# A change to a kernel

A Trainium2 kernel in Tile for eight cores. Each change is traced through the code before it is run; then its result is given, and at the end why.

## The inputs

From the reference program:

~~~python
kernel_name = 'mk_seq_postln_d1_jaxref_r8_f42381'
~~~

The reference program's inputs, by name, type and shape, before any split over the cores:

~~~text
L0_attn_hidden_states: bfloat16 [4, 512, 512]
L0_attn_wq: bfloat16 [512, 512]
L0_attn_bq: bfloat16 [512]
L0_attn_wk: bfloat16 [512, 512]
L0_attn_bk: bfloat16 [512]
L0_attn_wv: bfloat16 [512, 512]
L0_attn_bv: bfloat16 [512]
L0_attn_wl: bfloat16 [512, 512]
L0_attn_bl: bfloat16 [512]
L0_ffn_w1: bfloat16 [1376, 512]
L0_ffn_w2: bfloat16 [1376, 512]
L0_ffn_w3: bfloat16 [512, 1376]
~~~

## The kernel

This version passes the check below.

~~~python
import numpy as np
from concourse import mybir
from concourse.masks import make_identity
bf = mybir.dt.bfloat16
f32 = mybir.dt.float32
i16 = mybir.dt.int16
A = mybir.AluOpType
F = mybir.ActivationFunctionType
X = mybir.AxisListType.X
NF4 = np.array([-1.0, -0.6961928009986877, -0.5250730514526367, -0.39491748809814453,
                -0.28444138169288635, -0.18477343022823334, -0.09105003625154495, 0.0,
                0.07958029955625534, 0.16093020141124725, 0.24611230194568634,
                0.33791524171829224, 0.44070982933044434, 0.5626170039176941,
                0.7229568362236023, 1.0], dtype=np.float32)
BOUNDS = (NF4[:-1] + NF4[1:]) * np.float32(0.5)
KEY = 32767.0
GROUPS = [list(range(8))]
def _bf16(v):
    u = np.array(v, np.float32).view(np.uint32)
    u = (u + 0x7FFF + ((u >> 16) & 1)) & 0xFFFF0000
    return float(u.astype(np.uint32).view(np.float32))
def _steps():
    out = [None] * 15
    at = 0.0
    for k in range(7, 15):
        d = _bf16(float(NF4[k + 1]) - at)
        at += d
        out[k] = (float(BOUNDS[k]) * KEY, A.is_gt, d)
    at = 0.0
    for k in range(6, -1, -1):
        d = _bf16(float(NF4[k]) - at)
        at += d
        out[k] = (float(BOUNDS[k]) * KEY, A.is_le, d)
    return out
def input_shard_spec():
    a = ("core_a", "core_b", "hbm")
    return {
        "L0_attn_hidden_states": (("core_a", "core_b"), "hbm", None),
        "L0_ffn_w1": (None, a),
        "L0_ffn_w2": (None, a),
        "L0_ffn_w3": (a, None),
    }
def kernel(tc, ins, outs):
    nc = tc.nc
    V, S, P, T = nc.vector, nc.scalar, nc.gpsimd, nc.tensor
    x = ins["L0_attn_hidden_states"].rearrange("a s c -> (a s) c")
    w1, w2, w3 = ins["L0_ffn_w1"], ins["L0_ffn_w2"], ins["L0_ffn_w3"]
    out = outs[0].rearrange("a s c -> (a s) c")
    with tc.sbuf_pool(name="cst", bufs=1) as cst, tc.sbuf_pool(name="wk", bufs=2) as wk, \
            tc.sbuf_pool(name="stp", bufs=4) as stp, \
            tc.psum_pool(name="pd", bufs=3) as pd, tc.psum_pool(name="pq", bufs=1) as pq, \
            tc.psum_pool(name="ps", bufs=1) as ps:
        wa = cst.tile([128, 11, 2, 64], bf, name="wa")
        wb = cst.tile([128, 768], bf, name="wb")
        P.memset(wa[96:128, 10], 0.0)
        P.memset(wb[32:64, 640:768], 0.0)
        P.memset(wb[96:128, 640:768], 0.0)
        for i, w in enumerate((w1, w2)):
            nc.sync.dma_start(out=wa[:, 0:10, i, :], in_=w[0:1280, :].rearrange("(t p) c -> p t c", p=128))
            nc.scalar.dma_start(out=wa[0:96, 10, i, :], in_=w[1280:1376, :])
        w3f = w3.rearrange("d h -> (d h)").rearrange("(r f) -> r f", f=2752)
        nc.scalar.dma_start(out=wb[0:32, :], in_=w3f[:, 0:768])
        nc.scalar.dma_start(out=wb[32:64, 0:640], in_=w3f[:, 768:1408])
        nc.scalar.dma_start(out=wb[64:96, :], in_=w3f[:, 1344:2112])
        nc.scalar.dma_start(out=wb[96:128, 0:640], in_=w3f[:, 2112:2752])
        xT = cst.tile([128, 4, 256], bf, name="xT")
        nc.sync.dma_start_transpose(xT[:], x)
        xTp = cst.tile([128, 4, 2, 4, 32], bf, name="xTp")
        for n in range(4):
            P.tensor_copy(xTp[:, n], xT[:, n, :].rearrange("p (t j c) -> p t c j", t=2, c=4))
        wqkvT = []
        for n in ("q", "k", "v"):
            t = cst.tile([128, 4, 512], bf, name=f"w{n}T")
            nc.sync.dma_start_transpose(t[:], ins[f"L0_attn_w{n}"][:, :])
            wqkvT.append(t)
        xtok = cst.tile([128, 2, 512], bf, name="xtok")
        nc.sync.dma_start(out=xtok[:], in_=x.rearrange("(t p) c -> p t c", p=128))
        bias = cst.tile([128, 3, 512], bf, name="bias")
        P.memset(bias[:], 0.0)
        for i, n in enumerate(("q", "k", "v")):
            nc.sync.dma_start(out=bias[0:1, i, :], in_=ins[f"L0_attn_b{n}"].rearrange("(a n) -> a n", a=1))
        ident = cst.tile([128, 128], bf, name="ident")
        make_identity(nc, ident[:])
        one0 = cst.tile([128, 128], bf, name="one0")
        P.memset(one0[:], 0.0)
        P.memset(one0[0:1, :], 1.0)
        epsn = cst.tile([128, 2], f32, name="epsn")
        P.memset(epsn[:, 0:1], 1e-5)
        P.memset(epsn[:, 1:2], -0.5)
        qk = []
        for t in range(2):
            pair = []
            for n in range(2):
                z = cst.tile([128, 16, 32, 2], bf, name=f"qk{t}{n}")
                P.memset(z[:], 0.0)
                pair.append(z)
            qk.append(pair)
        v2 = []
        for t in range(2):
            z = cst.tile([128, 32, 18], bf, name=f"v2{t}")
            P.memset(z[:], 1.0)
            v2.append(z)
        steps = _steps()
        def keys(w, nblk, name):
            am = cst.tile([128, nblk], f32, name=f"am{name}")
            V.tensor_reduce(am[:], w, axis=X, op=A.max, apply_absolute_value=True)
            rc = cst.tile([128, nblk], f32, name=f"rc{name}")
            V.tensor_scalar(rc[:], am[:], 1.2e-38, None, op0=A.max)
            V.reciprocal(rc[:], rc[:])
            key = cst.tile([128, nblk, 64], i16, name=f"key{name}")
            V.scalar_tensor_tensor(key[:], w, KEY, rc[:].unsqueeze(2).broadcast_to([128, nblk, 64]),
                                   op0=A.mult, op1=A.mult)
            return am, key
        def dequant(w, nblk, name, banks):
            am, key = keys(w, nblk, name)
            kf = key[:].rearrange("p b c -> p (b c)")
            acc = [pd.tile([128, 512], f32, name=f"acc{name}{i}", tag="pd") for i in range(len(banks))]
            for n, (th, op, d) in enumerate(steps):
                s = stp.tile([128, nblk * 64], bf, name="step" + name)
                V.tensor_scalar(s[:], kf, th, d, op0=op, op1=A.mult)
                for i, (lo, hi) in enumerate(banks):
                    T.matmul(acc[i][:, 0:(hi - lo)], lhsT=ident[:], rhs=s[:, lo:hi], start=(n == 0), stop=(n == 14))
            dq = cst.tile([128, nblk, 64], bf, name=f"dq{name}")
            for i, (lo, hi) in enumerate(banks):
                b0, b1 = lo // 64, hi // 64
                V.tensor_tensor(out=dq[:, b0:b1, :], in0=acc[i][:, 0:(hi - lo)].rearrange("p (b c) -> p b c", c=64),
                                in1=am[:, b0:b1].unsqueeze(2).broadcast_to([128, b1 - b0, 64]), op=A.mult)
            return dq
        W12 = cst.tile([128, 8, 1376], bf, name="W12")
        W3T = cst.tile([128, 8, 11, 64], bf, name="W3T")
        dqa = dequant(wa[:].rearrange("p t w c -> p (t w) c"), 22, "a", [(0, 512), (512, 1024), (1024, 1408)])
        m12 = cst.tile([128, 1376], bf, name="m12")
        for c0, c1 in ((0, 4), (4, 8), (8, 11)):
            pt = pd.tile([128, 512], bf, name="pta", tag="pd")
            h0, h1 = 128 * c0, min(128 * c1, 1376)
            for t in range(c0, c1):
                k = 128 if t < 10 else 96
                T.transpose(pt[:, (t - c0) * 128:(t - c0) * 128 + k],
                            dqa[0:k, 2 * t:2 * t + 2, :].rearrange("p w c -> p (w c)"), ident[0:k, 0:k])
            S.copy(m12[:, h0:h1], pt[:, 0:h1 - h0])
        with tc.collective(replica_groups=GROUPS, shared_outs=[W12[:]], sems=1) as cc:
            inc = cc.remote_dma_broadcast_einops(W12[:], m12[:], remote_sem=cc.sems[0], repeat="R p f -> S p R f")
            cc.wait_inc(cc.sems[0], inc, acquire=[W12[:]])
        dqb = dequant(wb[:].rearrange("p (b c) -> p b c", c=64), 12, "b", [(0, 512), (512, 768)])
        db = dqb[:].rearrange("p b c -> p (b c)")
        m3 = cst.tile([128, 11, 64], bf, name="m3")
        P.memset(m3[96:128, 10, :], 0.0)
        m3v = m3[:].rearrange("p t (r b) -> p t b r", b=2)
        for b in range(2):
            pt = pd.tile([128, 512], bf, name="ptb", tag="pd")
            for xx in range(6):
                lo = xx * 128 + 32 * b
                m = min(128, 768 - lo)
                T.transpose(pt[0:m, xx * 64:(xx + 1) * 64], db[64 * b:64 * b + 64, lo:lo + m],
                            ident[64 * b:64 * b + 64, 64 * b:64 * b + 64])
            if b == 1:
                T.transpose(pt[96:128, 384:448], db[64:128, 0:32], ident[64:128, 64:128])
            pv = pt[:, 0:384].rearrange("p (x a r) -> p x a r", a=2, r=32)
            if b == 0:
                S.copy(m3v[:, 0:6, 0, :], pv[:, :, 0, :])
            else:
                S.copy(m3v[:, 0:5, 1, :], pv[:, 0:5, 0, :])
                S.copy(m3v[0:96, 5, 1, :], pv[0:96, 5, 0, :])
                S.copy(m3v[96:128, 5, 1, :], pt[96:128, 416:448])
            S.copy(m3v[:, 6:10, b, :], pv[:, 0:4, 1, :])
            S.copy(m3v[0:96, 10, b, :], pv[0:96, 4, 1, :])
        with tc.collective(replica_groups=GROUPS, shared_outs=[W3T[:]], sems=1) as cc:
            inc = cc.remote_dma_broadcast_einops(W3T[:].rearrange("p r t d -> p r (t d)"),
                                                 m3[:].rearrange("p t d -> p (t d)"),
                                                 remote_sem=cc.sems[0], repeat="R p f -> S p R f")
            cc.wait_inc(cc.sems[0], inc, acquire=[W3T[:]])
        x1s = []
        x1T = cst.tile([128, 8, 256], bf, name="x1T")
        def layernorm(r, o):
            st = wk.tile([128, 6], f32, name="st")
            V.bn_stats(st[:], r)
            mv = wk.tile([128, 2], f32, name="mv")
            V.bn_aggr(mv[:], st[:])
            rs = wk.tile([128, 1], f32, name="rs")
            P.tensor_tensor(out=rs[:], in0=mv[:, 1:2], in1=epsn[:, 0:1], op=A.add)
            P.tensor_tensor(out=rs[:], in0=rs[:], in1=epsn[:, 1:2], op=A.pow)
            V.tensor_scalar(o, r, mv[:, 0:1], rs[:], op0=A.subtract, op1=A.mult)
        for t in range(2):
            tok = slice(128 * t, 128 * t + 128)
            nat = xT[:, :, tok]
            prm = xTp[:, :, t].rearrange("p n c j -> p n (c j)")
            sc = []
            for n in range(3):
                pp = pq.tile([128, 512], f32, name="pqkv", tag="pq")
                for c in range(4):
                    T.matmul(pp[:], lhsT=nat[:, c] if n < 2 else prm[:, c], rhs=wqkvT[n][:, c, :],
                             start=(c == 0), stop=False)
                T.matmul(pp[:], lhsT=one0[:], rhs=bias[:, n, :], start=False, stop=True)
                if n < 2:
                    S.copy(qk[t][n][:, :, 0:16, :].rearrange("p a d b -> p a b d"),
                           pp[:].rearrange("p (a b d) -> p a b d", a=16, b=2))
                    z = wk.tile([128, 32, 32], bf, name=f"qkT{n}")
                    V.transpose(z[:].rearrange("p j h -> p (j h)").bitcast(f32).rearrange("p (j a) -> p a j", a=16),
                                qk[t][n][:].rearrange("p a d b -> p (a d b)").bitcast(f32).rearrange("p (a d) -> p a d", a=16))
                    sc.append(z)
                else:
                    vt = wk.tile([128, 512], bf, name="vt")
                    S.copy(vt[:], pp[:])
                    V.transpose(v2[t][:].rearrange("p j d -> p (j d)").bitcast(f32).rearrange("p (j d) -> p d j", d=9)[:, 0:8, :],
                                vt[:].bitcast(f32).rearrange("p (t d) -> p d t", d=8))
            qT, kT = sc
            big = ps.tile([128, 4, 512], f32, name="big", tag="ps")
            for m in range(8):
                for c in range(4):
                    for g in range(4):
                        gs = slice(32 * g, 32 * g + 32)
                        T.matmul(big[32 * c:32 * c + 32, g, 32 * m:32 * m + 32], lhsT=qT[gs, 4 * m + c, :],
                                 rhs=kT[gs, 4 * m + c, :], start=True, stop=True)
            sv = big[:, :, 0:256].rearrange("p g (m t) -> p g m t", t=32)
            mx = wk.tile([128, 4, 8], f32, name="mx")
            V.tensor_reduce(mx[:], sv, axis=X, op=A.max)
            df = wk.tile([128, 32, 32], f32, name="df")
            V.tensor_tensor(out=df[:].rearrange("p (g m) t -> p g m t", g=4), in0=sv,
                            in1=mx[:].unsqueeze(3).broadcast_to([128, 4, 8, 32]), op=A.subtract)
            pr = wk.tile([128, 16, 32, 2], bf, name="pr")
            S.activation(pr[:].rearrange("p a t b -> p a b t"), df[:].rearrange("p (a b) t -> p a b t", b=2),
                         F.Exp, scale=0.25)
            pT = wk.tile([128, 16, 32, 2], bf, name="pT")
            V.transpose(pT[:].rearrange("p a t b -> p (a t b)").bitcast(f32),
                        pr[:].rearrange("p a t b -> p (a t b)").bitcast(f32))
            for g in range(4):
                for m in range(8):
                    for c in range(4):
                        cs = slice(32 * c, 32 * c + 32)
                        j = 8 * g + m
                        T.matmul(big[32 * g:32 * g + 32, c, 256 + 17 * m:256 + 17 * m + 17], lhsT=pT[cs, j // 2, :, j % 2],
                                 rhs=v2[t][cs, j, 0:17], start=True, stop=True)
            cv = big[:, :, 256:392].rearrange("p c (m d) -> p c m d", d=17)
            rc = wk.tile([128, 4, 8], f32, name="rcs")
            V.reciprocal(rc[:], cv[:, :, :, 16])
            cn = wk.tile([128, 8, 4, 16], bf, name="cn")
            V.tensor_tensor(out=cn[:].rearrange("p m c d -> p c m d"), in0=cv[:, :, :, 0:16],
                            in1=rc[:].unsqueeze(3).broadcast_to([128, 4, 8, 16]), op=A.mult)
            ct = wk.tile([128, 512], bf, name="ct")
            V.transpose(ct[:].bitcast(f32).rearrange("p (h d) -> p d h", d=8),
                        cn[:].rearrange("p m c d -> p (m c d)").bitcast(f32).rearrange("p (j d) -> p d j", d=8))
            r = wk.tile([128, 512], f32, name="res")
            V.tensor_tensor(out=r[:], in0=ct[:], in1=xtok[:, t, :], op=A.add)
            x1 = cst.tile([128, 512], bf, name=f"x1{t}")
            layernorm(r[:], x1[:])
            x1s.append(x1)
            pt = pd.tile([128, 8, 128], bf, name="ptx", tag="pd")
            xd = wk.tile([128, 8, 2, 64], bf, name="xd")
            S.copy(xd[:], x1[:].rearrange("p (r c) -> p r c", c=64).unsqueeze(2).broadcast_to([128, 8, 2, 64]))
            for q in range(8):
                T.transpose(pt[:, q, :], xd[:, q].rearrange("p a c -> p (a c)"), ident[:])
            V.tensor_copy(x1T[:, :, tok], pt[:])
        po = [pd.tile([128, 512], f32, name=f"po{t}", tag="pd") for t in range(2)]
        for pi in range(6):
            tiles = [h for h in (2 * pi, 2 * pi + 1) if h < 11]
            gu = ps.tile([128, 4, 512], f32, name="gu", tag="ps")
            pg = gu[:, 2 * (pi % 2)]
            pu = gu[:, 2 * (pi % 2) + 1]
            n = len(tiles)
            mm = 128 if n == 2 else 96
            for i, h in enumerate(tiles):
                m = 128 if h < 10 else 96
                for q in range(8):
                    T.matmul(pg[0:m, 256 * i:256 * i + 256], lhsT=W12[0:64, q, 128 * h:128 * h + m], rhs=x1T[0:64, q, :],
                             start=(q == 0), stop=(q == 7))
                    T.matmul(pu[0:m, 256 * i:256 * i + 256], lhsT=W12[64:128, q, 128 * h:128 * h + m], rhs=x1T[64:128, q, :],
                             start=(q == 0), stop=(q == 7))
            sg = wk.tile([128, 512], bf, name="sg")
            S.activation(sg[0:mm, 0:256 * n], pg[0:mm, 0:256 * n], F.Silu)
            hT = wk.tile([128, 512], bf, name="hT")
            V.tensor_tensor(out=hT[0:mm, 0:256 * n], in0=sg[0:mm, 0:256 * n], in1=pu[0:mm, 0:256 * n], op=A.mult)
            for i, h in enumerate(tiles):
                m = 128 if h < 10 else 96
                for t in range(2):
                    T.matmul(po[t][:], lhsT=hT[0:m, 256 * i + 128 * t:256 * i + 128 * t + 128], rhs=W3T[0:m, :, h, :],
                             start=(h == 0), stop=(h == 10))
        every = cst.tile([128, 8, 2, 512], bf, name="every")
        ov = out.rearrange("(r t p) c -> p r t c", p=128, t=2)
        with tc.collective(replica_groups=GROUPS, shared_outs=[every[:]], sems=2) as cc:
            for t in range(2):
                r = wk.tile([128, 512], f32, name="res")
                V.tensor_tensor(out=r[:], in0=po[t][:], in1=x1s[t][:], op=A.add)
                y = wk.tile([128, 512], bf, name="y")
                layernorm(r[:], y[:])
                inc = cc.remote_dma_broadcast_einops(every[:, :, t, :], y[:], remote_sem=cc.sems[t], repeat="R p f -> S p R f")
            for t in range(2):
                cc.wait_inc(cc.sems[t], inc, acquire=[every[:, :, t, :]])
        for t in range(2):
            nc.sync.dma_start(out=ov[:, :, t, :], in_=every[:, :, t, :])
~~~

## The check

Each version is built for the chip and then run in the instruction-level simulator with its race detector on. The run must end, and the outputs must be finite and agree with the reference within bounds. A version can fail by a data race, a semaphore race, a deadlock, NaN or inf, wrong values, a read of memory that it has not written, or a refusal by the build. The simulator fills memory that was never written with NaN and refuses most reads of bytes that still belong to an earlier tile. Tile gives a tile its slot at its first write; tiles of one tag take their slots in the order in which the code first writes them, while other ready work may be reordered; a deadlock over slots is found when the kernel is built.

## Change 1, to the kernel above

~~~diff
--- before.py
+++ after.py
@@ -15,6 +15,8 @@
 BOUNDS = (NF4[:-1] + NF4[1:]) * np.float32(0.5)
 KEY = 32767.0
 GROUPS = [list(range(8))]
+ACT_A = (2, 5, 9, 12)
+ACT_B = (1, 4, 7, 9, 11, 13)
 def _bf16(v):
     u = np.array(v, np.float32).view(np.uint32)
     u = (u + 0x7FFF + ((u >> 16) & 1)) & 0xFFFF0000
@@ -42,248 +44,428 @@
     }
 def kernel(tc, ins, outs):
     nc = tc.nc
+    E = mybir.EngineType
+    with tc.sbuf_pool(name="cst", bufs=1) as cst, tc.sbuf_pool(name="wk", bufs=2) as wk, \
+            tc.sbuf_pool(name="stp", bufs=6) as stp, tc.psum_pool(name="pp", bufs=1) as pp, \
+            tc.manual_schedule(engines={E.PE, E.Activation, E.DVE, E.Pool, E.SP}):
+        _body(tc, ins, outs, cst, wk, stp, pp)
+def _body(tc, ins, outs, cst, wk, stp, pp):
+    nc = tc.nc
     V, S, P, T = nc.vector, nc.scalar, nc.gpsimd, nc.tensor
     x = ins["L0_attn_hidden_states"].rearrange("a s c -> (a s) c")
     w1, w2, w3 = ins["L0_ffn_w1"], ins["L0_ffn_w2"], ins["L0_ffn_w3"]
     out = outs[0].rearrange("a s c -> (a s) c")
-    with tc.sbuf_pool(name="cst", bufs=1) as cst, tc.sbuf_pool(name="wk", bufs=2) as wk, \
-            tc.sbuf_pool(name="stp", bufs=4) as stp, \
-            tc.psum_pool(name="pd", bufs=3) as pd, tc.psum_pool(name="pq", bufs=1) as pq, \
-            tc.psum_pool(name="ps", bufs=1) as ps:
-        wa = cst.tile([128, 11, 2, 64], bf, name="wa")
-        wb = cst.tile([128, 768], bf, name="wb")
-        P.memset(wa[96:128, 10], 0.0)
-        P.memset(wb[32:64, 640:768], 0.0)
-        P.memset(wb[96:128, 640:768], 0.0)
-        for i, w in enumerate((w1, w2)):
-            nc.sync.dma_start(out=wa[:, 0:10, i, :], in_=w[0:1280, :].rearrange("(t p) c -> p t c", p=128))
-            nc.scalar.dma_start(out=wa[0:96, 10, i, :], in_=w[1280:1376, :])
-        w3f = w3.rearrange("d h -> (d h)").rearrange("(r f) -> r f", f=2752)
-        nc.scalar.dma_start(out=wb[0:32, :], in_=w3f[:, 0:768])
-        nc.scalar.dma_start(out=wb[32:64, 0:640], in_=w3f[:, 768:1408])
-        nc.scalar.dma_start(out=wb[64:96, :], in_=w3f[:, 1344:2112])
-        nc.scalar.dma_start(out=wb[96:128, 0:640], in_=w3f[:, 2112:2752])
-        xT = cst.tile([128, 4, 256], bf, name="xT")
-        nc.sync.dma_start_transpose(xT[:], x)
-        xTp = cst.tile([128, 4, 2, 4, 32], bf, name="xTp")
-        for n in range(4):
-            P.tensor_copy(xTp[:, n], xT[:, n, :].rearrange("p (t j c) -> p t c j", t=2, c=4))
-        wqkvT = []
-        for n in ("q", "k", "v"):
-            t = cst.tile([128, 4, 512], bf, name=f"w{n}T")
-            nc.sync.dma_start_transpose(t[:], ins[f"L0_attn_w{n}"][:, :])
-            wqkvT.append(t)
-        xtok = cst.tile([128, 2, 512], bf, name="xtok")
-        nc.sync.dma_start(out=xtok[:], in_=x.rearrange("(t p) c -> p t c", p=128))
-        bias = cst.tile([128, 3, 512], bf, name="bias")
-        P.memset(bias[:], 0.0)
-        for i, n in enumerate(("q", "k", "v")):
-            nc.sync.dma_start(out=bias[0:1, i, :], in_=ins[f"L0_attn_b{n}"].rearrange("(a n) -> a n", a=1))
-        ident = cst.tile([128, 128], bf, name="ident")
-        make_identity(nc, ident[:])
-        one0 = cst.tile([128, 128], bf, name="one0")
-        P.memset(one0[:], 0.0)
-        P.memset(one0[0:1, :], 1.0)
-        epsn = cst.tile([128, 2], f32, name="epsn")
-        P.memset(epsn[:, 0:1], 1e-5)
-        P.memset(epsn[:, 1:2], -0.5)
-        qk = []
-        for t in range(2):
-            pair = []
-            for n in range(2):
-                z = cst.tile([128, 16, 32, 2], bf, name=f"qk{t}{n}")
-                P.memset(z[:], 0.0)
-                pair.append(z)
-            qk.append(pair)
-        v2 = []
-        for t in range(2):
-            z = cst.tile([128, 32, 18], bf, name=f"v2{t}")
-            P.memset(z[:], 1.0)
-            v2.append(z)
-        steps = _steps()
-        def keys(w, nblk, name):
-            am = cst.tile([128, nblk], f32, name=f"am{name}")
-            V.tensor_reduce(am[:], w, axis=X, op=A.max, apply_absolute_value=True)
-            rc = cst.tile([128, nblk], f32, name=f"rc{name}")
-            V.tensor_scalar(rc[:], am[:], 1.2e-38, None, op0=A.max)
-            V.reciprocal(rc[:], rc[:])
-            key = cst.tile([128, nblk, 64], i16, name=f"key{name}")
-            V.scalar_tensor_tensor(key[:], w, KEY, rc[:].unsqueeze(2).broadcast_to([128, nblk, 64]),
-                                   op0=A.mult, op1=A.mult)
-            return am, key
-        def dequant(w, nblk, name, banks):
-            am, key = keys(w, nblk, name)
-            kf = key[:].rearrange("p b c -> p (b c)")
-            acc = [pd.tile([128, 512], f32, name=f"acc{name}{i}", tag="pd") for i in range(len(banks))]
-            for n, (th, op, d) in enumerate(steps):
-                s = stp.tile([128, nblk * 64], bf, name="step" + name)
-                V.tensor_scalar(s[:], kf, th, d, op0=op, op1=A.mult)
-                for i, (lo, hi) in enumerate(banks):
-                    T.matmul(acc[i][:, 0:(hi - lo)], lhsT=ident[:], rhs=s[:, lo:hi], start=(n == 0), stop=(n == 14))
-            dq = cst.tile([128, nblk, 64], bf, name=f"dq{name}")
-            for i, (lo, hi) in enumerate(banks):
-                b0, b1 = lo // 64, hi // 64
-                V.tensor_tensor(out=dq[:, b0:b1, :], in0=acc[i][:, 0:(hi - lo)].rearrange("p (b c) -> p b c", c=64),
-                                in1=am[:, b0:b1].unsqueeze(2).broadcast_to([128, b1 - b0, 64]), op=A.mult)
-            return dq
-        W12 = cst.tile([128, 8, 1376], bf, name="W12")
-        W3T = cst.tile([128, 8, 11, 64], bf, name="W3T")
-        dqa = dequant(wa[:].rearrange("p t w c -> p (t w) c"), 22, "a", [(0, 512), (512, 1024), (1024, 1408)])
-        m12 = cst.tile([128, 1376], bf, name="m12")
-        for c0, c1 in ((0, 4), (4, 8), (8, 11)):
-            pt = pd.tile([128, 512], bf, name="pta", tag="pd")
-            h0, h1 = 128 * c0, min(128 * c1, 1376)
-            for t in range(c0, c1):
-                k = 128 if t < 10 else 96
-                T.transpose(pt[:, (t - c0) * 128:(t - c0) * 128 + k],
-                            dqa[0:k, 2 * t:2 * t + 2, :].rearrange("p w c -> p (w c)"), ident[0:k, 0:k])
-            S.copy(m12[:, h0:h1], pt[:, 0:h1 - h0])
-        with tc.collective(replica_groups=GROUPS, shared_outs=[W12[:]], sems=1) as cc:
-            inc = cc.remote_dma_broadcast_einops(W12[:], m12[:], remote_sem=cc.sems[0], repeat="R p f -> S p R f")
-            cc.wait_inc(cc.sems[0], inc, acquire=[W12[:]])
-        dqb = dequant(wb[:].rearrange("p (b c) -> p b c", c=64), 12, "b", [(0, 512), (512, 768)])
-        db = dqb[:].rearrange("p b c -> p (b c)")
-        m3 = cst.tile([128, 11, 64], bf, name="m3")
-        P.memset(m3[96:128, 10, :], 0.0)
-        m3v = m3[:].rearrange("p t (r b) -> p t b r", b=2)
-        for b in range(2):
-            pt = pd.tile([128, 512], bf, name="ptb", tag="pd")
-            for xx in range(6):
-                lo = xx * 128 + 32 * b
-                m = min(128, 768 - lo)
-                T.transpose(pt[0:m, xx * 64:(xx + 1) * 64], db[64 * b:64 * b + 64, lo:lo + m],
-                            ident[64 * b:64 * b + 64, 64 * b:64 * b + 64])
-            if b == 1:
-                T.transpose(pt[96:128, 384:448], db[64:128, 0:32], ident[64:128, 64:128])
-            pv = pt[:, 0:384].rearrange("p (x a r) -> p x a r", a=2, r=32)
-            if b == 0:
-                S.copy(m3v[:, 0:6, 0, :], pv[:, :, 0, :])
+    steps = _steps()
+    def banks(b, n, name, dt=f32):
+        return pp.tile([128, n, 512 if dt == f32 else 1024], dt, name=name, offset=2048 * b)
+    wa = cst.tile([128, 2, 11, 64], bf, name="wa")
+    for i, w in enumerate((w1, w2)):
+        nc.sync.dma_start(out=wa[0:96, i, :, :], in_=w[0:1056, :].rearrange("(p t) c -> p t c", t=11))
+        nc.scalar.dma_start(out=wa[96:128, i, 0:10, :], in_=w[1056:1376, :].rearrange("(p t) c -> p t c", t=10))
+    xT = cst.tile([128, 4, 256], bf, name="xT")
+    nc.sync.dma_start_transpose(xT[:], x)
+    wqkvT = []
+    for n in ("q", "k", "v"):
+        t = cst.tile([128, 4, 512], bf, name=f"w{n}T")
+        nc.sync.dma_start_transpose(t[:], ins[f"L0_attn_w{n}"][:, :])
+        wqkvT.append(t)
+    bias = cst.tile([1, 3, 512], bf, name="bias")
+    for i, n in enumerate(("q", "k", "v")):
+        nc.scalar.dma_start(out=bias[0:1, i, :], in_=ins[f"L0_attn_b{n}"].rearrange("(a n) -> a n", a=1))
+    wb = cst.tile([128, 26, 32], bf, name="wb")
+    V.memset(wb[:], 0.0)
+    w3f = w3.rearrange("d h -> (d h)").rearrange("(r f) -> r f", f=2752)
+    wbf = wb[:].rearrange("p b c -> p (b c)")
+    nc.scalar.dma_start(out=wbf[0:32, 32:800], in_=w3f[:, 0:768])
+    nc.scalar.dma_start(out=wbf[32:64, 0:832], in_=w3f[:, 1344:2176])
+    nc.scalar.dma_start(out=wbf[64:96, 32:672], in_=w3f[:, 768:1408])
+    nc.scalar.dma_start(out=wbf[96:128, 0:640], in_=w3f[:, 2112:2752])
+    xtok = cst.tile([128, 2, 512], bf, name="xtok")
+    nc.sync.dma_start(out=xtok[:], in_=x.rearrange("(t p) c -> p t c", p=128))
+    warm = cst.tile([128, 1], f32, name="warm")
+    V.memset(warm[:], 0.0)
+    S.activation(warm[:], warm[:], F.Exp)
+    ident = cst.tile([128, 128], bf, name="ident")
+    make_identity(nc, ident[:])
+    P.memset(wa[96:128, :, 10, :], 0.0)
+    one0 = cst.tile([1, 128], bf, name="one0")
+    V.memset(one0[:], 1.0)
+    ones = cst.tile([128, 128], bf, name="ones")
+    V.memset(ones[:], 1.0)
+    nhalf = cst.tile([128, 1], f32, name="nhalf")
+    V.memset(nhalf[:], -0.5)
+    thr = cst.tile([128, 15], f32, name="thr")
+    scaled = {}
+    for k in sorted(set(ACT_A) | set(ACT_B)):
+        V.memset(thr[:, k:k + 1], -steps[k][0])
+        scaled[k] = cst.tile([128, 128], bf, name=f"sc{k}")
+        V.tensor_scalar(scaled[k][:], ident[:], abs(steps[k][2]) * 0.5, None, op0=A.mult)
+    basis = {}
+    for name, ks in (("a", ACT_A), ("b", ACT_B)):
+        base = sum(steps[k][2] * 0.5 for k in ks)
+        hi = _bf16(base)
+        lo = _bf16(base - hi)
+        basis[name] = []
+        for n, v in enumerate((hi, lo)):
+            if v != 0.0:
+                z = cst.tile([128, 128], bf, name=f"base{name}{n}")
+                V.tensor_scalar(z[:], ident[:], v, None, op0=A.mult)
+                basis[name].append(z)
+    qk = []
+    for t in range(2):
+        pair = []
+        for n in range(2):
+            z = cst.tile([128, 16, 32, 2], bf, name=f"qk{t}{n}")
+            P.memset(z[:].rearrange("p a d b -> p a (d b)")[:, :, 32:64], 0.0)
+            pair.append(z)
+        qk.append(pair)
+    v2 = []
+    for t in range(2):
+        z = cst.tile([128, 32, 18], bf, name=f"v2{t}")
+        P.memset(z[:, :, 16:18], 1.0)
+        v2.append(z)
+    class Dequant:
+        def __init__(self, name, keyf, width, act, matmuls, pool):
+            self.name, self.keyf, self.width, self.mm, self.pool = name, keyf, width, matmuls, pool
+            self.dve = [k for k in range(15) if k not in act]
+            self.act = list(act)
+            self.left = len(basis[name]) + 15
+            self.n = 0
+        def _acc(self, src, eye):
+            self.mm(src, eye, self.n == 0, self.n == self.left - 1)
+            self.n += 1
+        def base(self):
+            for z in basis[self.name]:
+                self._acc(None, z)
+        def step(self, n=1):
+            for _ in range(n):
+                k = self.dve.pop(0)
+                th, op, d = steps[k]
+                src = self.pool.tile([128, self.width], bf, name="step" + self.name)
+                V.tensor_scalar(src[:], self.keyf, th, d, op0=op, op1=A.mult)
+                self._acc(src, ident)
+        def sign(self):
+            k = self.act.pop(0)
+            src = self.pool.tile([128, self.width], bf, name="step" + self.name)
+            S.activation(src[:], self.keyf, F.Sign, bias=thr[:, k:k + 1])
+            return lambda: self._acc(src, scaled[k])
+    W12 = cst.tile([128, 8, 1376], bf, name="W12")
+    W3T = cst.tile([128, 8, 11, 64], bf, name="W3T")
+    every = cst.tile([128, 8, 2, 512], bf, name="every")
+    ama = cst.tile([128, 11, 2], bf, name="ama")
+    keya = cst.tile([128, 11, 2, 64], i16, name="keya")
+    amrep = cst.tile([128, 11, 2, 64], bf, name="amrep")
+    rca = cst.tile([128, 11, 2], f32, name="rca")
+    for w in range(2):
+        V.tensor_reduce(ama[:, :, w], wa[:, w], axis=X, op=A.max, apply_absolute_value=True)
+        V.tensor_scalar(rca[:, :, w], ama[:, :, w], 1.2e-38, None, op0=A.max)
+        V.reciprocal(rca[:, :, w], rca[:, :, w])
+    for w in range(2):
+        V.scalar_tensor_tensor(keya[:, :, w, :], wa[:, w], KEY, rca[:, :, w].unsqueeze(2).broadcast_to([128, 11, 64]),
+                               op0=A.mult, op1=A.mult)
+    xTp = cst.tile([128, 4, 2, 4, 32], bf, name="xTp")
+    P.tensor_copy(amrep[:].rearrange("p t w c -> p (t w) c"),
+                  ama[:].rearrange("p t w -> p (t w)").unsqueeze(2).broadcast_to([128, 22, 64]))
+    for n in range(4):
+        P.tensor_copy(xTp[:, n], xT[:, n, :].rearrange("p (t j c) -> p t c j", t=2, c=4))
+    D = banks(0, 4, "Da")
+    def mm_a(src, eye, start, stop):
+        for t in range(11):
+            for i in range(4):
+                p = slice(32 * i, 32 * i + 32)
+                T.matmul(D[:, i, 32 * t:32 * t + 32], lhsT=ones[p, :] if src is None else src[p, 128 * t:128 * t + 128],
+                         rhs=eye[p, p], start=start and t == 0, stop=stop, skip_group_check=True)
+    x1s, x1T = [None, None], cst.tile([128, 2, 8, 128], bf, name="x1T")
+    def layernorm(r, o):
+        st = wk.tile([128, 6], f32, name="st")
+        V.bn_stats(st[:], r)
+        mv = wk.tile([128, 2], f32, name="mv")
+        V.bn_aggr(mv[:], st[:])
+        ve = wk.tile([128, 1], f32, name="ve")
+        V.tensor_scalar(ve[:], mv[:, 1:2], 1e-5, None, op0=A.add)
+        rs = wk.tile([128, 1], f32, name="rs")
+        P.tensor_tensor(out=rs[:], in0=ve[:], in1=nhalf[:], op=A.pow)
+        return lambda: V.tensor_scalar(o, r, mv[:, 0:1], rs[:], op0=A.subtract, op1=A.mult)
+    class Attention:
+        def __init__(self, t, qb):
+            self.t, self.qb, self.qkT = t, qb, [None, None]
+        def proj(self, n):
+            t = self.t
+            ps = banks(self.qb[n], 1, f"pqkv{t}{n}")[:, 0]
+            for c in range(4):
+                l = xT[:, c, 128 * t:128 * t + 128] if n < 2 else xTp[:, c, t].rearrange("p c j -> p (c j)")
+                T.matmul(ps, lhsT=l, rhs=wqkvT[n][:, c, :], start=(c == 0), stop=False)
+            T.matmul(ps, lhsT=one0[:], rhs=bias[:, n, :], start=False, stop=True)
+            self.ps = ps
+        def evict(self, n):
+            t, ps = self.t, self.ps
+            if n < 2:
+                S.copy(qk[t][n][:, :, 0:16, :].rearrange("p a d b -> p a b d"),
+                       ps.rearrange("p (a b d) -> p a b d", a=16, b=2))
             else:
-                S.copy(m3v[:, 0:5, 1, :], pv[:, 0:5, 0, :])
-                S.copy(m3v[0:96, 5, 1, :], pv[0:96, 5, 0, :])
-                S.copy(m3v[96:128, 5, 1, :], pt[96:128, 416:448])
-            S.copy(m3v[:, 6:10, b, :], pv[:, 0:4, 1, :])
-            S.copy(m3v[0:96, 10, b, :], pv[0:96, 4, 1, :])
-        with tc.collective(replica_groups=GROUPS, shared_outs=[W3T[:]], sems=1) as cc:
-            inc = cc.remote_dma_broadcast_einops(W3T[:].rearrange("p r t d -> p r (t d)"),
-                                                 m3[:].rearrange("p t d -> p (t d)"),
-                                                 remote_sem=cc.sems[0], repeat="R p f -> S p R f")
-            cc.wait_inc(cc.sems[0], inc, acquire=[W3T[:]])
-        x1s = []
-        x1T = cst.tile([128, 8, 256], bf, name="x1T")
-        def layernorm(r, o):
-            st = wk.tile([128, 6], f32, name="st")
-            V.bn_stats(st[:], r)
-            mv = wk.tile([128, 2], f32, name="mv")
-            V.bn_aggr(mv[:], st[:])
-            rs = wk.tile([128, 1], f32, name="rs")
-            P.tensor_tensor(out=rs[:], in0=mv[:, 1:2], in1=epsn[:, 0:1], op=A.add)
-            P.tensor_tensor(out=rs[:], in0=rs[:], in1=epsn[:, 1:2], op=A.pow)
-            V.tensor_scalar(o, r, mv[:, 0:1], rs[:], op0=A.subtract, op1=A.mult)
-        for t in range(2):
-            tok = slice(128 * t, 128 * t + 128)
-            nat = xT[:, :, tok]
-            prm = xTp[:, :, t].rearrange("p n c j -> p n (c j)")
-            sc = []
-            for n in range(3):
-                pp = pq.tile([128, 512], f32, name="pqkv", tag="pq")
-                for c in range(4):
-                    T.matmul(pp[:], lhsT=nat[:, c] if n < 2 else prm[:, c], rhs=wqkvT[n][:, c, :],
-                             start=(c == 0), stop=False)
-                T.matmul(pp[:], lhsT=one0[:], rhs=bias[:, n, :], start=False, stop=True)
-                if n < 2:
-                    S.copy(qk[t][n][:, :, 0:16, :].rearrange("p a d b -> p a b d"),
-                           pp[:].rearrange("p (a b d) -> p a b d", a=16, b=2))
-                    z = wk.tile([128, 32, 32], bf, name=f"qkT{n}")
-                    V.transpose(z[:].rearrange("p j h -> p (j h)").bitcast(f32).rearrange("p (j a) -> p a j", a=16),
-                                qk[t][n][:].rearrange("p a d b -> p (a d b)").bitcast(f32).rearrange("p (a d) -> p a d", a=16))
-                    sc.append(z)
-                else:
-                    vt = wk.tile([128, 512], bf, name="vt")
-                    S.copy(vt[:], pp[:])
-                    V.transpose(v2[t][:].rearrange("p j d -> p (j d)").bitcast(f32).rearrange("p (j d) -> p d j", d=9)[:, 0:8, :],
-                                vt[:].bitcast(f32).rearrange("p (t d) -> p d t", d=8))
-            qT, kT = sc
-            big = ps.tile([128, 4, 512], f32, name="big", tag="ps")
+                self.vt = wk.tile([128, 512], bf, name="vt")
+                S.copy(self.vt[:], ps)
+        def turn(self, n):
+            t = self.t
+            if n < 2:
+                z = wk.tile([128, 32, 32], bf, name=f"qkT{n}")
+                V.transpose(z[:].rearrange("p j h -> p (j h)").bitcast(f32).rearrange("p (j a) -> p a j", a=16),
+                            qk[t][n][:].rearrange("p a d b -> p (a d b)").bitcast(f32).rearrange("p (a d) -> p a d", a=16))
+                self.qkT[n] = z
+            else:
+                V.transpose(v2[t][:].rearrange("p j d -> p (j d)").bitcast(f32).rearrange("p (j d) -> p d j", d=9)[:, 0:8, :],
+                            self.vt[:].bitcast(f32).rearrange("p (t d) -> p d t", d=8))
+        def scores(self, b):
+            self.big = big = banks(b, 4, f"big{self.t}")
+            qT, kT = self.qkT
             for m in range(8):
                 for c in range(4):
                     for g in range(4):
                         gs = slice(32 * g, 32 * g + 32)
                         T.matmul(big[32 * c:32 * c + 32, g, 32 * m:32 * m + 32], lhsT=qT[gs, 4 * m + c, :],
-                                 rhs=kT[gs, 4 * m + c, :], start=True, stop=True)
-            sv = big[:, :, 0:256].rearrange("p g (m t) -> p g m t", t=32)
-            mx = wk.tile([128, 4, 8], f32, name="mx")
-            V.tensor_reduce(mx[:], sv, axis=X, op=A.max)
-            df = wk.tile([128, 32, 32], f32, name="df")
-            V.tensor_tensor(out=df[:].rearrange("p (g m) t -> p g m t", g=4), in0=sv,
-                            in1=mx[:].unsqueeze(3).broadcast_to([128, 4, 8, 32]), op=A.subtract)
-            pr = wk.tile([128, 16, 32, 2], bf, name="pr")
-            S.activation(pr[:].rearrange("p a t b -> p a b t"), df[:].rearrange("p (a b) t -> p a b t", b=2),
-                         F.Exp, scale=0.25)
-            pT = wk.tile([128, 16, 32, 2], bf, name="pT")
-            V.transpose(pT[:].rearrange("p a t b -> p (a t b)").bitcast(f32),
-                        pr[:].rearrange("p a t b -> p (a t b)").bitcast(f32))
+                                 rhs=kT[gs, 4 * m + c, :], start=(m == 0), stop=False, skip_group_check=True)
+            self.sv = big[:, :, 0:256].rearrange("p g (m t) -> p g m t", t=32)
+        def rowmax(self):
+            self.mx = wk.tile([128, 4, 8], bf, name="mx")
+            V.tensor_reduce(self.mx[:], self.sv, axis=X, op=A.max, negate=True)
+        def submax(self):
             for g in range(4):
-                for m in range(8):
+                T.matmul(self.sv[:, g], lhsT=ident[:], rhs=self.mx[:, g, :].unsqueeze(2).broadcast_to([128, 8, 32]),
+                         start=False, stop=True, skip_group_check=True)
+        def exp(self):
+            self.pr = wk.tile([128, 16, 32, 2], bf, name="pr")
+            S.activation(self.pr[:].rearrange("p (g a) t b -> p g a b t", g=4),
+                         self.sv.rearrange("p g (a b) t -> p g a b t", b=2), F.Exp, scale=0.25)
+        def turn_p(self):
+            self.pT = wk.tile([128, 16, 32, 2], bf, name="pT")
+            V.transpose(self.pT[:].rearrange("p a t b -> p (a t b)").bitcast(f32),
+                        self.pr[:].rearrange("p a t b -> p (a t b)").bitcast(f32))
+        def context(self):
+            for m in range(8):
+                for g in range(4):
                     for c in range(4):
                         cs = slice(32 * c, 32 * c + 32)
                         j = 8 * g + m
-                        T.matmul(big[32 * g:32 * g + 32, c, 256 + 17 * m:256 + 17 * m + 17], lhsT=pT[cs, j // 2, :, j % 2],
-                                 rhs=v2[t][cs, j, 0:17], start=True, stop=True)
-            cv = big[:, :, 256:392].rearrange("p c (m d) -> p c m d", d=17)
+                        T.matmul(self.big[32 * g:32 * g + 32, c, 256 + 17 * m:256 + 17 * m + 17],
+                                 lhsT=self.pT[cs, j // 2, :, j % 2], rhs=v2[self.t][cs, j, 0:17],
+                                 start=True, stop=True, skip_group_check=True)
+        def normalize(self):
+            cv = self.big[:, :, 256:392].rearrange("p c (m d) -> p c m d", d=17)
             rc = wk.tile([128, 4, 8], f32, name="rcs")
             V.reciprocal(rc[:], cv[:, :, :, 16])
             cn = wk.tile([128, 8, 4, 16], bf, name="cn")
             V.tensor_tensor(out=cn[:].rearrange("p m c d -> p c m d"), in0=cv[:, :, :, 0:16],
                             in1=rc[:].unsqueeze(3).broadcast_to([128, 4, 8, 16]), op=A.mult)
-            ct = wk.tile([128, 512], bf, name="ct")
-            V.transpose(ct[:].bitcast(f32).rearrange("p (h d) -> p d h", d=8),
+            self.ct = wk.tile([128, 512], bf, name="ct")
+            V.transpose(self.ct[:].bitcast(f32).rearrange("p (h d) -> p d h", d=8),
                         cn[:].rearrange("p m c d -> p (m c d)").bitcast(f32).rearrange("p (j d) -> p d j", d=8))
-            r = wk.tile([128, 512], f32, name="res")
-            V.tensor_tensor(out=r[:], in0=ct[:], in1=xtok[:, t, :], op=A.add)
-            x1 = cst.tile([128, 512], bf, name=f"x1{t}")
-            layernorm(r[:], x1[:])
-            x1s.append(x1)
-            pt = pd.tile([128, 8, 128], bf, name="ptx", tag="pd")
-            xd = wk.tile([128, 8, 2, 64], bf, name="xd")
-            S.copy(xd[:], x1[:].rearrange("p (r c) -> p r c", c=64).unsqueeze(2).broadcast_to([128, 8, 2, 64]))
+        def residual(self, b):
+            t = self.t
+            self.r = banks(b, 1, f"res{t}")[:, 0]
+            T.matmul(self.r, lhsT=ident[:], rhs=xtok[:, t, :], start=True, stop=False)
+            T.matmul(self.r, lhsT=ident[:], rhs=self.ct[:], start=False, stop=True)
+        def norm(self):
+            x1s[self.t] = cst.tile([128, 512], bf, name=f"x1{self.t}")
+            self.fin = layernorm(self.r, x1s[self.t][:])
+        def turn_x(self, b):
+            t = self.t
+            self.pt = banks(b, 1, f"ptx{t}", bf)[:, 0].rearrange("p (q k) -> p q k", q=8)
             for q in range(8):
-                T.transpose(pt[:, q, :], xd[:, q].rearrange("p a c -> p (a c)"), ident[:])
-            V.tensor_copy(x1T[:, :, tok], pt[:])
-        po = [pd.tile([128, 512], f32, name=f"po{t}", tag="pd") for t in range(2)]
-        for pi in range(6):
-            tiles = [h for h in (2 * pi, 2 * pi + 1) if h < 11]
-            gu = ps.tile([128, 4, 512], f32, name="gu", tag="ps")
-            pg = gu[:, 2 * (pi % 2)]
-            pu = gu[:, 2 * (pi % 2) + 1]
-            n = len(tiles)
-            mm = 128 if n == 2 else 96
-            for i, h in enumerate(tiles):
-                m = 128 if h < 10 else 96
-                for q in range(8):
-                    T.matmul(pg[0:m, 256 * i:256 * i + 256], lhsT=W12[0:64, q, 128 * h:128 * h + m], rhs=x1T[0:64, q, :],
+                for u in range(2):
+                    T.transpose(self.pt[64 * u:64 * u + 64, q, :], x1s[t][:, 64 * q:64 * q + 64], ident[:])
+            S.copy(x1T[:, t], self.pt)
+    hTs = [cst.tile([128, 11, 128], bf, name=f"hT{t}") for t in range(2)]
+    HT = ((0, 4), (4, 8), (8, 11))
+    def up_mm(t, n, b):
+        h0, h1 = HT[n]
+        gu = banks(b, 2, f"gu{t}{n}")
+        for h in range(h0, h1):
+            m = 128 if h < 10 else 96
+            cols = slice(128 * (h - h0), 128 * (h - h0) + 128)
+            for q in range(8):
+                for u in range(2):
+                    us = slice(64 * u, 64 * u + 64)
+                    T.matmul(gu[0:m, u, cols], lhsT=W12[us, q, 128 * h:128 * h + m], rhs=x1T[us, t, q, :],
                              start=(q == 0), stop=(q == 7))
-                    T.matmul(pu[0:m, 256 * i:256 * i + 256], lhsT=W12[64:128, q, 128 * h:128 * h + m], rhs=x1T[64:128, q, :],
-                             start=(q == 0), stop=(q == 7))
+        return gu
+    def up_act(t, n, gu):
+        h0, h1 = HT[n]
+        for a, b2, m in ((h0, h1, 128),) if h1 < 11 else ((h0, 10, 128), (10, 11, 96)):
+            cs = slice(128 * (a - h0), 128 * (b2 - h0))
             sg = wk.tile([128, 512], bf, name="sg")
-            S.activation(sg[0:mm, 0:256 * n], pg[0:mm, 0:256 * n], F.Silu)
-            hT = wk.tile([128, 512], bf, name="hT")
-            V.tensor_tensor(out=hT[0:mm, 0:256 * n], in0=sg[0:mm, 0:256 * n], in1=pu[0:mm, 0:256 * n], op=A.mult)
-            for i, h in enumerate(tiles):
-                m = 128 if h < 10 else 96
-                for t in range(2):
-                    T.matmul(po[t][:], lhsT=hT[0:m, 256 * i + 128 * t:256 * i + 128 * t + 128], rhs=W3T[0:m, :, h, :],
-                             start=(h == 0), stop=(h == 10))
-        every = cst.tile([128, 8, 2, 512], bf, name="every")
-        ov = out.rearrange("(r t p) c -> p r t c", p=128, t=2)
-        with tc.collective(replica_groups=GROUPS, shared_outs=[every[:]], sems=2) as cc:
-            for t in range(2):
-                r = wk.tile([128, 512], f32, name="res")
-                V.tensor_tensor(out=r[:], in0=po[t][:], in1=x1s[t][:], op=A.add)
-                y = wk.tile([128, 512], bf, name="y")
-                layernorm(r[:], y[:])
-                inc = cc.remote_dma_broadcast_einops(every[:, :, t, :], y[:], remote_sem=cc.sems[t], repeat="R p f -> S p R f")
-            for t in range(2):
-                cc.wait_inc(cc.sems[t], inc, acquire=[every[:, :, t, :]])
-        for t in range(2):
-            nc.sync.dma_start(out=ov[:, :, t, :], in_=every[:, :, t, :])
+            S.activation(sg[0:m, cs], gu[0:m, 0, cs], F.Silu)
+            V.tensor_tensor(out=hTs[t][0:m, a:b2, :].rearrange("p h k -> p (h k)"), in0=sg[0:m, cs],
+                            in1=gu[0:m, 1, cs], op=A.mult)
+    def down(t, b):
+        po = banks(b, 1, f"po{t}")[:, 0]
+        T.matmul(po, lhsT=ident[:], rhs=x1s[t][:], start=True, stop=False)
+        for h in range(11):
+            m = 128 if h < 10 else 96
+            T.matmul(po, lhsT=hTs[t][0:m, h, :], rhs=W3T[0:m, :, h, :], start=False, stop=(h == 10))
+        y = wk.tile([128, 512], bf, name="y")
+        layernorm(po, y[:])()
+        return y
+    qa = Dequant("a", keya[:].rearrange("p t w c -> p (t w c)"), 1408, ACT_A, mm_a, stp)
+    a0, a1 = Attention(0, (4, 5, 4)), Attention(1, (2, 3, 2))
+    qa.base()
+    s = qa.sign()
+    qa.step(2)
+    a0.proj(0)
+    qa.step(2)
+    s()
+    s = qa.sign()
+    a0.evict(0)
+    ptm = banks(6, 2, "ptm", bf)
+    for t in range(11):
+        T.transpose(ptm[:, t // 8, 128 * (t % 8):128 * (t % 8) + 128],
+                    amrep[:, t].rearrange("p w c -> p (w c)"), ident[:])
+    amT = cst.tile([128, 11, 128], bf, name="amT")
+    S.copy(amT[:].rearrange("p t q -> p (t q)"), ptm[:].rearrange("p b w -> p (b w)")[:, 0:1408])
+    qa.step(2)
+    a0.proj(1)
+    s()
+    s = qa.sign()
+    a0.evict(1)
+    qa.step(2)
+    s()
+    s = qa.sign()
+    qa.step(3)
+    a0.proj(2)
+    a0.turn(0)
+    a0.evict(2)
+    with tc.collective(replica_groups=GROUPS, shared_outs=[W12[:], W3T[:], every[:]], sems=5) as cc:
+        def broadcast(dst, src, n):
+            inc = cc.remote_dma_broadcast_einops(dst, src, remote_sem=cc.sems[n], repeat="R p f -> S p R f")
+            return lambda: cc.wait_inc(cc.sems[n], inc, acquire=[dst])
+        halves = cst.tile([128, 26], bf, name="halves")
+        V.tensor_reduce(halves[:], wb[:], axis=X, op=A.max, apply_absolute_value=True)
+        a0.turn(1)
+        amb = cst.tile([128, 26], bf, name="amb")
+        V.memset(amb[:], 0.0)
+        for i in range(4):
+            p = slice(32 * i, 32 * i + 32)
+            o, n = (1, 12) if i % 2 == 0 else (0, 13)
+            hv = halves[p, o:o + 2 * n].rearrange("p (k j) -> p k j", j=2)
+            V.tensor_tensor(out=amb[p, o:o + 2 * n].rearrange("p (k j) -> p k j", j=2),
+                            in0=hv[:, :, 0].unsqueeze(2).broadcast_to([32, n, 2]),
+                            in1=hv[:, :, 1].unsqueeze(2).broadcast_to([32, n, 2]), op=A.max)
+        rcb = cst.tile([128, 26], f32, name="rcb")
+        V.tensor_scalar(rcb[:], amb[:], 1.2e-38, None, op0=A.max)
+        V.reciprocal(rcb[:], rcb[:])
+        a0.scores(4)
+        s()
+        m12 = cst.tile([128, 1376], bf, name="m12")
+        def scale_a(i0, i1):
+            nt = 11 if i1 < 4 else 10
+            h = 352 * i0
+            V.tensor_tensor(out=m12[:, h:h + (i1 - i0) * 32 * nt].rearrange("p (i q u) -> p i u q", i=i1 - i0, u=nt),
+                            in0=D[:, i0:i1, 0:32 * nt].rearrange("p i (u q) -> p i u q", q=32),
+                            in1=amT[:, 0:nt, 32 * i0:32 * i1].rearrange("p u (i q) -> p i u q", q=32), op=A.mult)
+        scale_a(0, 2)
+        g0 = broadcast(W12[:, :, 0:704], m12[:, 0:704], 0)
+        scale_a(2, 3)
+        scale_a(3, 4)
+        g1 = broadcast(W12[:, :, 704:1376], m12[:, 704:1376], 1)
+        g0()
+        g1()
+        keyb = cst.tile([128, 26, 32], i16, name="keyb")
+        V.scalar_tensor_tensor(keyb[:], wb[:], KEY, rcb[:].unsqueeze(2).broadcast_to([128, 26, 32]),
+                               op0=A.mult, op1=A.mult)
+        amrb = cst.tile([128, 26, 32], bf, name="amrb")
+        P.tensor_copy(amrb[:], amb[:].unsqueeze(2).broadcast_to([128, 26, 32]))
+        D3 = banks(0, 2, "Db")
+        WIN = [(0, n) for n in range(6)] + [(1, n) for n in range(5)]
+        def mm_b(src, eye, start, stop):
+            for n in range(6):
+                for a in range(2):
+                    if (a, n) in WIN:
+                        p = slice(64 * a, 64 * a + 64)
+                        T.matmul(D3[:, a, 64 * n:64 * n + 64],
+                                 lhsT=ones[p, :] if src is None else src[p, 32 + 128 * n:160 + 128 * n],
+                                 rhs=eye[p, p], start=start and n == 0, stop=stop, skip_group_check=True)
+        qb = Dequant("b", keyb[:].rearrange("p b c -> p (b c)"), 832, ACT_B, mm_b, stp)
+        a0.turn(2)
+        a0.rowmax()
+        sb = qb.sign()
+        a0.submax()
+        a1.proj(0)
+        a0.exp()
+        a1.evict(0)
+        qb.base()
+        qb.step(2)
+        sb()
+        a1.proj(1)
+        a0.turn_p()
+        sb = qb.sign()
+        a0.context()
+        a1.evict(1)
+        qb.step(1)
+        a1.turn(0)
+        sb()
+        sb = qb.sign()
+        a1.proj(2)
+        a0.normalize()
+        a1.evict(2)
+        a0.residual(3)
+        qb.step(2)
+        a1.turn(1)
+        sb()
+        sb = qb.sign()
+        a0.norm()
+        qb.step(1)
+        a1.scores(4)
+        a0.fin()
+        a0.turn_x(2)
+        a1.turn(2)
+        a1.rowmax()
+        sb()
+        sb = qb.sign()
+        qb.step(3)
+        a1.submax()
+        a1.exp()
+        sb()
+        sb = qb.sign()
+        pmb = banks(2, 2, "pmb", bf)
+        amTb = cst.tile([128, 11, 64], bf, name="amTb")
+        amv = amrb[:].rearrange("p b c -> p (b c)")
+        for n in range(6):
+            for a in range(2):
+                if (a, n) in WIN:
+                    p = slice(64 * a, 64 * a + 64)
+                    T.transpose(pmb[:, a, 64 * n:64 * n + 64], amv[p, 32 + 128 * n:160 + 128 * n], ident[p, p])
+        for a, (k0, k1) in enumerate(((0, 6), (6, 11))):
+            S.copy(amTb[:, k0:k1, :].rearrange("p k d -> p (k d)"), pmb[:, a, 0:64 * (k1 - k0)])
+        a1.turn_p()
+        a1.context()
+        sb()
+        m3 = cst.tile([128, 11, 64], bf, name="m3")
+        for a, (k0, k1) in enumerate(((0, 6), (6, 11))):
+            V.tensor_tensor(out=m3[:, k0:k1, :].rearrange("p k (r b) -> p k b r", b=2),
+                            in0=D3[:, a, 0:64 * (k1 - k0)].rearrange("p (k b r) -> p k b r", b=2, r=32),
+                            in1=amTb[:, k0:k1, :].rearrange("p k (b r) -> p k b r", b=2), op=A.mult)
+        g3 = broadcast(W3T[:].rearrange("p r t d -> p r (t d)"), m3[:].rearrange("p t d -> p (t d)"), 2)
+        g3()
+        a1.normalize()
+        a1.residual(3)
+        a1.norm()
+        u0 = up_mm(0, 0, 0)
+        a1.fin()
+        a1.turn_x(2)
+        u1 = up_mm(0, 1, 4)
+        up_act(0, 0, u0)
+        u2 = up_mm(0, 2, 6)
+        up_act(0, 1, u1)
+        up_act(0, 2, u2)
+        u0 = up_mm(1, 0, 0)
+        y0 = down(0, 2)
+        broadcast(every[:, :, 0, :], y0[:], 3)()
+        up_act(1, 0, u0)
+        u1 = up_mm(1, 1, 4)
+        up_act(1, 1, u1)
+        u2 = up_mm(1, 2, 6)
+        up_act(1, 2, u2)
+        y1 = down(1, 3)
+        broadcast(every[:, :, 1, :], y1[:], 4)()
+    ov = out.rearrange("(r t p) c -> p r t c", p=128, t=2)
+    for t in range(2):
+        nc.sync.dma_start(out=ov[:, :, t, :], in_=every[:, :, t, :])
~~~

### Trace

1. Hunks in order.
   - Constants `ACT_A` (4 ids) and `ACT_B` (6 ids).
   - `manual_schedule` over all five engines; PSUM pool `pp` with fixed `offset=2048 * b`; `stp` at 6 buffers.
   - `wa` becomes [128,2,11,64]; `wb` becomes [128,26,32]; `bias` and `one0` shrink to one partition; partial memsets of `qk` and `v2`.
   - `thr`, `scaled`, `basis` and `Dequant`, with some steps as Sign on ScalarE.
   - `mm_a` and `mm_b` transpose while accumulating in `Da` (banks 0-3) and `Db` (banks 0-1).
   - `Attention` in stages: the row maximum is subtracted by matmul, the residual is added by matmul.
   - One collective with five semaphores replaces three.
   - The FFN runs per token tile in fixed banks.

2. `wa` rows: partitions 0-95 take 11 rows each (1056), 96-127 take 10 (320), total 1376. Slot 10 of 96-127 is zeroed by `P.memset(wa[96:128, :, 10, :], 0.0)` before the reduces. `scale_a` uses `"p (i q u) -> p i u q"` at base 352*i0. For i=0, q=1, u=0 the column is 11, and partition 1 starts at row 11. For i=3, nt=10, the base is 1056 and the last column is 1056+31*10+9=1375. Rows land correctly.

3. Does Sign equal the step? For k>=7, d*(key>th) = d/2 + d/2*sign. For k<7, d<0 and d*(key<=th) = d/2 + |d|/2*sign. `scaled` holds |d|*0.5, exact since d is bf16; `basis` holds the sum of d/2 as hi plus lo. `thr` is -th for each used k. The base matmul contracts `ones[p, :]` with a 32x32 diagonal in `mm_a` and a 64x64 one in `mm_b`, giving the constant in each output. Equivalent.

4. Counts. DVE steps for a: 15-4=11; calls 2+2+2+2+3=11. Signs: four calls, four `s()`, the last after `a0.scores(4)`. For b: 15-6=9; calls 2+1+2+1+3=9; six signs, six `sb()`. `left` is len(basis)+15, so stop falls on the last closure and start on the first base. The last accumulation precedes `scale_a` and `m3` in the code.

5. Accumulation bits. `mm_a`: `start and t == 0` clears bank i over all four quadrants (M=128); t=1..10 find clear bits and overwrite; later steps add. 11*32=352 columns fit 512. Row tile i writes only bank i, which answers the Trainium skill's PSUM page, where different row tiles must not write one bank at once. `mm_b`: half a writes bank a, at most 384 columns, cleared at n=0. Closed.

6. Step-tile slots, six per name. sign1 takes slot 0, the four steps slots 1-4, sign2 slot 5 after `s()`. The next step takes a freed slot, whose matmul was queued earlier. The longest hold is sign4 across three steps. No cycle.

7. Fixed banks: does a tile get written before an overlapping older one is finished?
   - Banks 4-7: pqkv00 (4), pqkv01 (5), ptm (6-7), pqkv02 (4), all evicted before `scores(4)`; big0 ends at `a0.normalize()`, before `a1.scores(4)`; big1 ends at `a1.normalize()`, before `up_mm(0, 1, 4)`.
   - Banks 2-3: Da ends at `scale_a(3, 4)`; pqkv10 (2), pqkv11 (3), pqkv12 (2), res0 (3) after `a1.evict(1)`, ptx0 (2) after `a1.evict(2)`, pmb after `a0.fin()` and the ptx0 copy, res1 (3), ptx1 (2), po0 (2), po1 (3).
   - Banks 0-1: Da, Db until `m3`, gu00, then gu10 after `up_act(0, 0, u0)`.
   Every predecessor's last reader is earlier in the code. In-order issue finds no cycle.

8. Scores and maximum. `start=(m == 0)` for each (c,g) clears bank g, quadrant c; m=1..7 overwrite. All 256 columns then have bits set, so `submax` with start=False adds. `mx` is bf16 and negated; the same rounded shift applies to a whole row, so softmax cancels it. Is a bf16 output of a max reduce refused as low precision? A maximum selects a value and accumulates no rounding; only the one stored value rounds, and `ama` is exact from bf16 inputs. No printed line shows a check on max, though that check is not visible. The context's start=True clears bits only after `exp` has read the scores, through pr and pT.

9. Exp operand: the input collapses to g and a 256-run, the output to (g a), b, t. The Trainium skill's SBUF page gives an operand a 4-D layout, so both fit.

10. W3 windows. Partition 0-31, position 32+128n is flat 128n; partition 32-63 is 1344+32+128n=1376+128n, so h=128n for the odd d. Second half: 768+128n and 2112+32+128n=2144+128n=1376+768+128n. The last window (n=4) covers h 1280-1407; rows 96-127 are foreign but finite, and `W3T[0:m, :, h, :]` with m=96 leaves them out. Scale pairs: offset 1 with 12 pairs, offset 0 with 13; 1344=21*64 and 2112=33*64 start on quantization blocks. The memset covers padding in `wb`, and a zero scale gives key 0. Output `(r b)` gives d=2r+b.

11. Unwritten reads. `qk` d=0..15 comes from `evict`, 16..31 from the memset. `v2` columns 16-17 come from the memset, 0-15 from `turn(2)`, which precedes each `context()`. `thr` columns are read only for set k. `bias` K=1 uses partition 0 of both operands. Does its small row tile race the K=128 matmuls in the bank? Both use row group 0, and the Trainium skill states matmuls start and complete in program order. Closed.

12. Transposed x1: two transposes per q fill partitions 0-63 and 64-127 of a 2048-byte bank. `up_mm` sends u=0 and u=1 to separate banks; each column group closes at q=7 before the next start. `down` seeds po with ident times x1, start=True, then adds 11 terms. `layernorm` reads PSUM with one tensor input on VectorE; Pool touches only SBUF `ve`, `nhalf` and `rs`.

13. Collective: five broadcasts use sems 0-4 once each, and each `wait_inc` follows its own send. m12 columns 0-703 are sent while 704 onward is written, so they are disjoint. All cores send before waiting, so waits are satisfiable. `every` and `W3T` have no earlier local accessor. How the builder places waits under manual scheduling is not shown.

14. Forecast: no printed line yields a fault. The riskiest new access is the accumulation of `submax` onto score bits, closed by `start=(m == 0)` in each bank and quadrant. The residual doubt is a builder rule on bf16 reduce output or manual bank placement. A pass is expected.

Verdict before the run: it passes the check (chance of passing: 75 in 100).

### Result

The version passed the check.

## Why change 1 passed

A near version failed with a data race:

~~~text
concourse.bass_interp.WorkerRaceCondition: Worker process crashed during simulation: 8 (exit code 1)
[cut]
~~~

From that version to this one:

~~~diff
--- before.py
+++ after.py
@@ -426,11 +426,14 @@
         sb()
         sb = qb.sign()
-        pmb = banks(3, 1, "pmb", bf)[:, 0, 0:704].rearrange("p (n d) -> p n d", d=64)
+        pmb = banks(2, 2, "pmb", bf)
         amTb = cst.tile([128, 11, 64], bf, name="amTb")
         amv = amrb[:].rearrange("p b c -> p (b c)")
-        for k, (a, n) in enumerate(WIN):
-            p = slice(64 * a, 64 * a + 64)
-            T.transpose(pmb[:, k, :], amv[p, 32 + 128 * n:160 + 128 * n], ident[p, p])
-        S.copy(amTb[:], pmb)
+        for n in range(6):
+            for a in range(2):
+                if (a, n) in WIN:
+                    p = slice(64 * a, 64 * a + 64)
+                    T.transpose(pmb[:, a, 64 * n:64 * n + 64], amv[p, 32 + 128 * n:160 + 128 * n], ident[p, p])
+        for a, (k0, k1) in enumerate(((0, 6), (6, 11))):
+            S.copy(amTb[:, k0:k1, :].rearrange("p k d -> p (k d)"), pmb[:, a, 0:64 * (k1 - k0)])
         a1.turn_p()
         a1.context()
~~~

The place that could most easily break is the transposition of the w3 scales into `pmb`. Its two halves read different rows: `p = slice(64 * a, 64 * a + 64)` makes a=0 a transpose from partitions 0-63 and a=1 one from 64-127, so they run in different row tiles of TensorE.

The near version placed all eleven outputs in one tile, `banks(3, 1, "pmb", bf)`. Every output spans 128 partitions, so both row tiles wrote all four quadrants of bank 3. The Trainium skill's PSUM page decides it: different row tiles may not access one PSUM bank at the same time, the ISA does not prevent it, and software must order them. Queue order on TensorE is not enough here, since row tiles run concurrently.

The near run ended in `WorkerRaceCondition`. The printed part names no pair, so the pair is likely the last a=0 transpose and the first a=1 transpose in bank 3.

The passing version takes `banks(2, 2, "pmb", bf)` and writes `pmb[:, a, 64 * n:64 * n + 64]`: half 0 goes only to bank 2, half 1 only to bank 3. At most 6*64 = 384 bf16 columns, 768 bytes, lie in each. `mm_a` and `mm_b` keep the same rule by indexing the bank with `i` and `a`.

On a chip. No chip run of this version is shown, and a pass in the simulator leaves that open.

The trace in hindsight. The forecast was right. Step 5 decided it: it applied the row-tile rule to `mm_a` and gave each `mm_b` half its own bank. The same test was not made for `pmb`; step 7 checked only when banks 2-3 became free, so the place where the near version broke went unexamined.

Step 8 left a builder check unseen, and the pass settles that the bf16 maximum is accepted. Step 13 left the builder's wait placement under manual scheduling open; this run met no fault there. Recounted: 11 and 9 DVE steps, 4 and 6 signs, column 1375, 352 columns per bank. Step 6 is false in "The longest hold is sign4 across three steps": the first `qa.sign()` is held across two calls of `qa.step(2)`, so across four steps, as the step's own slots 1-4 show. Six slots still cover it, so its conclusion stands.

To carry over. When transposes or matmuls of one tiling mode contract over different partition groups with no wait or explicit drain between them, check that each row tile writes its own PSUM bank or its own quadrants, for every small helper tile as well as the main accumulators; TensorE queue order does not separate such row tiles.
